# A change to a kernel

A Trainium2 kernel in raw Bass. Each change is traced through the code before it is run; then its result is given, and at the end why.

## The inputs

The reference program's inputs, by name, type and shape:

~~~text
L0_attn_hidden_states: float32 [1, 1024, 256]
L0_attn_q_proj_w: float32 [3072, 256]
L0_attn_kv_a_proj_w: float32 [128, 256]
L0_attn_kv_a_ln_w: float32 [64]
L0_attn_kv_b_proj_w: float32 [4096, 64]
L0_attn_o_proj_w: float32 [256, 2048]
L0_ffn_router_weight: float32 [64, 256]
L0_ffn_gate_up_proj: float32 [64, 256, 192]
L0_ffn_down_proj: float32 [64, 96, 256]
L1_attn_w_f: float32 [256, 256]
L1_attn_w_i: float32 [256, 256]
L1_attn_w_v: float32 [256, 256]
L1_attn_w_q: float32 [256, 256]
L1_attn_w_ro: float32 [256, 256]
L1_attn_w_aux: float32 [256, 256]
L1_attn_w_up: float32 [256, 256]
L1_attn_w_gate: float32 [256, 256]
L1_attn_w_down: float32 [256, 256]
L1_attn_init_state: float32 [256]
L1_ffn_router_w: float32 [256, 8]
L1_ffn_w1: float32 [8, 256, 1024]
L1_ffn_w2: float32 [8, 512, 256]
L1_ffn_w_gate: float32 [256, 1024]
L1_ffn_w_up: float32 [256, 1024]
L1_ffn_w_down: float32 [1024, 256]
~~~

## The kernel

This version passes the check below. Parts that the changes do not touch are left out, as marked.

~~~python
import concourse.bass as bass
from concourse import mybir
from contextlib import ExitStack
P = 128
T, HID = 1024, 256
TILES = T // P
HC = HID // P
HEADS, NOPE, ROPE, VDIM, RANK = 16, 128, 64, 128, 64
QDIM = NOPE + ROPE
PAIRS = HEADS // 2
LN_EPS, RMS_EPS = 1e-5, 1e-6
BANK = 512
MASKED = -1e30
E0, TOP0, CAP, I0 = 64, 8, 128, 96
SLOTS = E0 * CAP
E1, TOP1, I1, SH = 8, 2, 512, 1024
QUAD = 4
# ... lines 18 to 23 stand in the diff
          w_mix, router1, w1, w2, sh_gate, sh_up, sh_down, out):
    f32, f32r, bf16, i32, u32 = (mybir.dt.float32, mybir.dt.float32r, mybir.dt.bfloat16,
                                 mybir.dt.int32, mybir.dt.uint32)
    ALU, ACT, AX = mybir.AluOpType, mybir.ActivationFunctionType, mybir.AxisListType
    ctx = ExitStack()
    with ctx:
        def sb(name, shape, dt=f32):
            return ctx.enter_context(nc.sbuf_tensor(name, shape, dt))
        def sem(name):
            return ctx.enter_context(nc.semaphore(name))
        def carve(area):
            at = [0]
            def cut(*dims):
# ... lines 37 to 39 left out
                piece = area[:, at[0]:at[0] + n]
                at[0] += n
                if len(dims) == 2:
                    piece = piece.rearrange("p (a b) -> p a b", a=dims[0])
                elif len(dims) == 3:
# ... lines 45 to 47 left out
        area1 = sb("area1", [P, HEADS * T])
# ... lines 49 to 53 left out
        ident = sb("ident", [P, P])
        ident_bf = sb("ident_bf", [P, P], bf16)
        causal = sb("causal", [P, P], bf16)
        minus_half = sb("minus_half", [P, TILES])
        x_in = cutA2(TILES, HID)
        prob_rows = [area2[:, 2048 + 1024 * m:3072 + 1024 * m] for m in range(6)] + [
            area4[:, 1024 + 1024 * m:2048 + 1024 * m] for m in range(ROWS_KEPT - 6)]
# ... lines 61 to 63 left out
        xT_hi = sb("xT_hi", [P, HC, T], f32r)
        xT_lo = sb("xT_lo", [P, HC, T], f32r)
        wkv_a = cutA3(HC, P)
        lnw = sb("lnw", [P, RANK])
        wkb = cutA3(HEADS, RANK)
# ... lines 69 to 73 left out
        weff_lo = sb("weff_lo", [P, 2, HC, P], f32r)
        wvo = cutA3(HEADS * HID)
        qT = area1
        q_hi = sb("q_hi", [P, 2, P], f32r)
        q_lo = sb("q_lo", [P, 2, P], f32r)
        q_his = [q_hi[:]] + [weff_hi[:, u] for u in range(2)]
        q_los = [q_lo[:]] + [weff_lo[:, u] for u in range(2)]
        ms = sb("ms", [P, TILES])
        rms = sb("rms", [P, TILES])
# ... lines 83 to 91 stand in the diff
        sgd = sb("sgd", [P, 2, BANK])
        ctxT = sgd
        zeros_bf = sb("zeros_bf", [P, HID], bf16)
        stats = sb("stats", [P, 6])
        mv = sb("mv", [P, 2, 2])
        rstd = sb("rstd", [P, 2])
        x1 = sb("x1", [P, TILES, HID])
        zero_rows = area4[:, 6144 - T:]
        cutB4b = carve(area4[:, 1024:])
        router0 = sb("router0", [P, HC, E0])
        earlier = sb("earlier", [P, P], bf16)
        ones_bf = sb("ones_bf", [P, P], bf16)
        iota_e = sb("iota_e", [P, E0])
        spare = cutB4(TILES, TOP0)
        x1T = sb("x1T", [P, HC, P])
        logits = cutB4(E0)
        left = cutB4(E0)
# ... lines 109 to 111 left out
        chosen = sb("chosen", [P, TILES, E0], bf16)
        chosen_before = sb("chosen_before", [P, TILES, E0], bf16)
        place = cutB4(E0)
        onehot = wkb.rearrange("p h r -> p (h r)")[:, 0:TOP0 * E0].rearrange("p (a b) -> p a b", a=TOP0)
        placed = wkb.rearrange("p h r -> p (h r)")[:, TOP0 * E0:].rearrange("p (a b) -> p a b", a=TOP0)
# ... lines 117 to 148 left out
        x3T_hi, x3T_lo = xT_hi, xT_lo
        shw_hi, shw_lo = (k[:].rearrange("p (u m c n) -> p u m c n", u=2, m=2, c=HC) for k in (kT_hi, kT_lo))
        hs = cutD3(SC, BANK)
        cutE3 = carve(area3[:, TILES * HID + HC * T:])
        xd, xdT = cutE3(2, HID), cutE3(2, HC, P)
        hd, hdT = cutE3(BANK), cutE3(2, BANK)
# ... lines 155 to 177 left out
        result = area1[:, TILES * TOP1 * HID:TILES * (TOP1 + 1) * HID].rearrange("p (t n) -> p t n", t=TILES)
        xd_d = nc.dram_tensor("xd_d", (BLOCKS * P, HID), f32).ap()
        yd_d = nc.dram_tensor("yd_d", (BLOCKS * P, HID), f32).ap()
        xe_d = nc.dram_tensor("xe_d", (SLOTS + T * TOP0, HID), f32).ap()
        ye_d = nc.dram_tensor("ye_d", (SLOTS, HID), f32).ap()
        banks = [ctx.enter_context(nc.psum_tensor(f"scores{u}", [P, 2 * BANK], f32)) for u in range(2)]
        pT = [ctx.enter_context(nc.psum_tensor(f"probsT_ps{u}", [P, BANK], f32)) for u in range(2)]
        misc = ctx.enter_context(nc.psum_tensor("misc_ps", [P, BANK], f32))
# ... lines 186 to 194 stand in the diff
        consts, made = sem("consts"), sem("made")
        x_split, kv_ready, sq_done, keys_done, kT_ps, k_split, lat_split = (
            sem(n) for n in ("x_split", "kv_ready", "sq_done", "keys_done", "kT_ps", "k_split", "lat_split"))
        weff_ps, weff_f32, weff_split, wvo_ps, wvo_done, qT_ps, qT_done = (
            sem(n) for n in ("weff_ps", "weff_f32", "weff_split", "wvo_ps", "wvo_done", "qT_ps", "qT_done"))
        q_half, q_split, scores_ready, max_ready, probs_ready = (
            sem(n) for n in ("q_half", "q_split", "scores_ready", "max_ready", "probs_ready"))
        pT_ps, hi_done, lo_done, ctx_step, ctx_copied, rinv_done, out_ready, out_read = (
            sem(n) for n in ("pT_ps", "hi_done", "lo_done", "ctx_step", "ctx_copied", "rinv_done", "out_ready",
                             "out_read"))
# ... lines 205 to 207 left out
        block = ctx.enter_context(nc.Block())
        zeroed, ld_router0, x1T_psd, x1T_done, logits_done, logits_read, chosen_done, place_done, place_read, send_done = (
            sem(n) for n in ("zeroed", "ld_router0", "x1T_psd", "x1T_done", "logits_done", "logits_read", "chosen_done",
                             "place_done", "place_read", "send_done"))
# ... lines 212 to 238 left out
        rec_ps = [[half[0], half[1], half[2]], [half[3], pT[0], pT[1]]]
        passed = sem("passed")
        shw_half, shw_split, x3T_half, x3T_split = (sem(n) for n in ("shw_half", "shw_split", "x3T_half", "x3T_split"))
        x1_flat = x1[:].rearrange("p t n -> p (t n)")
# ... lines 243 to 274 left out
            return TILES + (t if isinstance(t, int) and t < 2 else 2 * t - 2)
        def rank3(t):
            return TILES + (2 * t + 3 if not isinstance(t, int) or t < TILES - 2 else TILES + t)
        def tile_of(G):
            return G // SETS
        def blocks_to(G):
            q, g = divmod(G, SETS)
            return SETS * q * (q + 1) // 2 + g * (q + 1)
# ... lines 283 to 292 stand in the diff
            for G in range(GROUPS + 2):
                for i in range(QUAD):
                    body(G, i, QUAD * G + i)
        @block.sync
        def _(sp):
            sp.dma_start(xT_in[:], xT.rearrange("(c p) t -> p c t", p=P)).then_inc(ld_xT, 16)
            sp.dma_start(wkv_a[:], wkv_aT.rearrange("(c p) n -> p c n", p=P)).then_inc(ld_kv, 16)
            sp.dma_start(wkb[:], wkv_b.rearrange("(h a p) r -> a p h r", a=2, p=P)[0]).then_inc(ld_head[0], 16)
            sp.dma_start(lnw[:], bass.AP(kv_ln.tensor, 0, [[0, P], [1, RANK]])).then_inc(ld_head[1], 16)
            wq_v = wq.rearrange("(h d) n -> d h n", d=QDIM)
            wr_v = wq_ropeT.rearrange("(c p) (h r) -> p c h r", p=P, h=HEADS)
# ... lines 304 to 322 left out
            sp.dma_start(router0[:], router0T.rearrange("(c p) e -> p c e", p=P)).then_inc(ld_router0, 16)
# ... lines 324 to 344 left out
            sp.wait_ge(pT_ps, blocks_to(GROUPS))
# ... lines 346 to 361 left out
            with sp.Fori(1, E0 // RING) as i:
# ... lines 363 to 365 left out
            sp.wait_ge(ye_ps, E0)
# ... lines 367 to 392 left out
        @block.gpsimd
        def _(pool):
            pool.memset(ident[:], 0.0).then_inc(made, 1)
            pool.memset(causal[:], 0.0).then_inc(made, 1)
# ... lines 397 to 399 left out
            pool.affine_select(out=ident[:], in_=ident[:], compare_op=ALU.not_equal, fill=1.0, base=0,
                               pattern=[[-1, P]], channel_multiplier=1).then_inc(made, 1)
            pool.affine_select(out=causal[:], in_=causal[:], compare_op=ALU.is_ge, fill=MASKED, base=0,
                               pattern=[[-1, P]], channel_multiplier=1).then_inc(made, 1)
            pool.wait_ge(made, 6)
            pool.tensor_copy(ident_bf[:], ident[:]).then_inc(consts, 1)
# ... lines 406 to 412 left out
            pool.iota(iota_e[:], pattern=[[1, E0]], base=0, channel_multiplier=0,
# ... lines 414 to 424 left out
            def split_q(m):
                qt, h = divmod(2 * m, HEADS)
                two = qT[:, h * T:(h + 2) * T].rearrange("p (h t) -> p h t", h=2)[:, :, qt * P:(qt + 1) * P]
                if m >= 3:
                    pool.wait_ge(scores_ready, 2 * (m - 3) + 2)
                pool.tensor_copy(q_his[m % 3], two).then_inc(q_half, 1)
                pool.wait_ge(q_half, m + 1)
                pool.tensor_tensor(q_los[m % 3], two, q_his[m % 3].bitcast(f32), ALU.subtract).then_inc(q_split, 1)
            def rstd_of(k, s=0):
                pool.wait_ge(var_done, k + 1)
                pool.tensor_tensor(rstd[:, s:s + 1], mv[:, s, 1:2], minus_half[:, 0:1], ALU.pow).then_inc(rstd_done, 1)
            def send(t, k):
                pool.wait_ge(send_done, t + 1)
                pool.indirect_dma_start(xe_d, bass.IndirectOffsetOnAxis(send_i[:, t, k:k + 1], 0),
                                        x1[:, t, :], None).then_inc(sent[k % 2], 16)
            pool.wait_ge(qT_done, HEADS)
            for m in range(3):
                split_q(m)
            def pool_slot(G, i, n):
                if n % 2 == 0 and n // 2 + 3 < TILES * PAIRS:
                    split_q(n // 2 + 3)
                t, at = divmod(n - 2 * HEADS, HEADS)
                if t == 0 and at == 0:
# ... lines 448 to 456 stand in the diff
                if first == 0:
                    if past(t, 2):
                        pool.wait_ge(combined, t - 1)
                    pool.sem_inc(passed, 1)
                    pool.tensor_copy(fetch_now[:, u, :], fetch_flat[:, bass.ds(t * TOP0, TOP0)]).then_inc(gath_idx, 1)
                    hold(pool, gath_idx, t + 1)
                for k in range(first, behind):
                    pool.indirect_dma_start(gathered[:, u, k, :], None, ye_d,
# ... lines 465 to 467 left out
            for u in range(RING // 2):
                pool.wait_ge(st_ye[u], 16 * E0 // RING)
# ... lines 470 to 472 left out
            rstd_of(rank2(0), 0)
            fetch(1, 1, part, TOP0)
            def roots_and_rows(t, u):
                if before(t, TILES - 2):
                    fetch(t + 2, u, 0, part)
                if before(t, TILES - 1):
                    rstd_of(rank2(t + 1), 0)
                if before(t, TILES - 2):
                    fetch(t + 2, u, part, TOP0)
                if past(t, 1):
                    rstd_of(rank3(t - 1), 1)
            steps_two(pool, roots_and_rows)
            rstd_of(rank3(TILES - 1), 1)
            pool.wait_ge(slots1_ready, 1)
            for t in range(TILES):
                for k in range(TOP1):
                    pool.indirect_dma_start(xd_d, bass.IndirectOffsetOnAxis(slot1[:, t, k:k + 1], 0),
                                            x1[:, t, :], None).then_inc(sent1, 16)
# ... lines 491 to 496 left out
            for t in range(TILES):
                rstd_of(3 * TILES + t, t % 2)
        @block.scalar
        def _(act):
            act.wait_ge(kv_ready, 1)
            act.activation(sq[:], banks[1][:].rearrange("p (t n) -> p t n", t=TILES)[:, :, 0:RANK],
                           ACT.Square).then_inc(sq_done, 1)
            def weff_copy(h, u):
                act.wait_ge(weff_ps, h + 1)
                act.copy(weff[:, u, :, 0:RANK],
                         pT[u][:, 0:HC * RANK].rearrange("p (c r) -> p c r", c=HC)).then_inc(weff_f32, 1)
            def q_copy(h, u):
                hold(act, qT_ps, h + 1)
                act.activation(qT[:, bass.ds(h * T, T)], banks[u][:], ACT.Copy,
                               scale=float(QDIM) ** -0.5).then_inc(qT_done, 1)
            weff_copy(0, 0)
            weff_copy(1, 1)
            q_copy(0, 0)
            with act.Fori(1, PAIRS) as j:
                weff_copy(2 * j, 0)
                q_copy(2 * j - 1, 1)
                weff_copy(2 * j + 1, 1)
# ... lines 519 to 541 stand in the diff
                    act.wait_ge(out_ready, QUAD * (G - 1))
                act.copy(ctxT[:, G % 2, :], ctx_ps[:]).then_inc(ctx_copied, 1)
            def copy_x1T(t):
# ... lines 545 to 564 stand in the diff
            act.activation(weight[:], weight[:], ACT.Exp).then_inc(exp0, 1)
            def expert_act(e, u):
                b = u % 2
                act.wait_ge(gu_ready, e + 1)
                act.activation(sg[:, b, :], half[b][0:I0, 0:P], ACT.Silu).then_inc(silu_done, 1)
            ye_v = ye_d.rearrange("(e p) n -> p e n", p=P)
            def expert_out(e, u):
                act.wait_ge(ye_ps, e + 1)
                if past(e, RING) and u % 2 == 0:
                    act.wait_ge(st_ye[u // 2], turn(e, u) - 16)
                act.copy(ye[:, u, :], half[2 + u % 2][:, 0:HID]).then_inc(ye_done, 1)
# ... lines 576 to 582 left out
            with act.Fori(1, E0 // RING - 1) as i:
# ... lines 584 to 586 left out
            for e in range(E0 - RING, E0):
                if e + 1 < E0:
                    expert_act(e + 1, (e + 1) % RING)
                expert_out(e, e % RING)
            def copy_x2T(t, u):
                act.wait_ge(x2T_psd, t + 1)
                act.copy(x2T[:, u], x1T_ps_c).then_inc(x2T_done, 1)
                hold(act, x2_done, t + 1)
                act.activation(x1_flat[:, bass.ds(t * HID, HID)], x2[:, u, :], ACT.Copy).then_inc(x2T_done, 1)
# ... lines 596 to 619 left out
            for b in range(2):
                act.wait_ge(x3T_ps, b + 1)
                act.copy(x3T[:, 0, b * BANK:(b + 1) * BANK], half[b]).then_inc(x3T_done, 1)
            def round_weights(n):
# ... lines 624 to 626 left out
                for m, w in enumerate((sh_g, sh_u)):
                    act.copy(shw_hi[:, n % 2, m], w[:, :, k * P:(k + 1) * P]).then_inc(shw_half, 1)
# ... lines 629 to 631 left out
            for b in range(2):
                for c in range(HC):
                    act.copy(x3T_hi[:, c, b * BANK:(b + 1) * BANK],
                             x3T[:, c, b * BANK:(b + 1) * BANK]).then_inc(x3T_half, 1)
# ... lines 636 to 638 left out
            def shared_act(b):
                for n in range(b * SC, (b + 1) * SC):
# ... lines 641 to 643 left out
                    act.activation(sgd[:, n % 2, :], half[n % 2], ACT.Silu).then_inc(gs_silu, 1)
# ... lines 645 to 647 left out
            def block_act(i, u):
# ... lines 649 to 651 left out
                act.activation(sgd[:, u, :], half[2 * u], ACT.Silu).then_inc(sgd_done, 1)
            def block_T(i, u):
# ... lines 654 to 656 left out
                act.copy(xdT[:, u], x1T_ps_c).then_inc(xdT_done, 1)
            def block_out(i, u):
# ... lines 659 to 661 left out
                act.copy(yd[:, u, :], acc[:, 0:HID]).then_inc(yd_done, 1)
# ... lines 663 to 684 left out
        @block.vector
        def _(dve):
            dve.wait_ge(ld_xT, 16)
            dve.tensor_copy(xT_hi[:], xT_in[:]).then_inc(x_split, 1)
            dve.wait_ge(x_split, 1)
            dve.tensor_tensor(xT_lo[:], xT_in[:], xT_hi[:].bitcast(f32), ALU.subtract).then_inc(x_split, 1)
            def split_weff(h, u, i):
# ... lines 692 to 697 left out
                dve.tensor_tensor(weff_lo[:, u], weff[:, u], weff_hi[:, u].bitcast(f32),
                                  ALU.subtract).then_inc(weff_split, 1)
# ... lines 700 to 702 left out
            kv_ps = banks[1][:].rearrange("p (t n) -> p t n", t=TILES)
            dve.wait_ge(sq_done, 1)
            dve.tensor_reduce(ms[:], sq[:], AX.X, ALU.add).then_inc(dve_step, 1)
# ... lines 706 to 715 left out
            dve.wait_ge(kT_ps, 1)
            dve.tensor_copy(kT_hi[:], banks[1][:]).then_inc(k_split, 1)
            dve.wait_ge(k_split, 1)
            dve.tensor_tensor(kT_lo[:], banks[1][:], kT_hi[:].bitcast(f32), ALU.subtract).then_inc(k_split, 1)
            wvo_copy(0)
            with dve.Fori(1, PAIRS) as j:
                split_weff(2 * j, 0, j)
                split_weff(2 * j + 1, 1, j)
# ... lines 724 to 735 stand in the diff
            def add_head(n):
                t, h = divmod(n, HEADS)
                s, k = stat_of(n)
                dve.wait_ge(out_ready, n + 1)
                if h == 0:
                    dve.wait_ge(ld_x, 16)
                    dve.wait_ge(rinv_done, n // QUAD + 1)
                else:
                    dve.wait_ge(out_read, n)
                dve.scalar_tensor_tensor(x1[:, t, :], out_ps, rinv[:, s, k:k + 1], x1[:, t, :] if h else x_in[:, t, :],
                                         ALU.mult, ALU.add).then_inc(out_read, 1)
# ... lines 747 to 752 left out
            def normalise(k, src, dst, s=0):
                dve.wait_ge(rstd_done, k + 1)
                return dve.tensor_scalar(dst, src, mv[:, s, 0:1], rstd[:, s:s + 1], ALU.subtract, ALU.mult)
            def layernorm(k, src, dst, eps):
                variance(k, src, eps)
                return normalise(k, src, dst)
            def attention_variance(t):
                dve.wait_ge(out_read, (t + 1) * HEADS)
                variance(t, x1[:, t, :], LN_EPS)
            def finish_tile(t):
# ... lines 763 to 772 stand in the diff
                link(dve.max(top_v[:, t, :], logits))
                link(dve.max_index(top_i[:, t, :], top_v[:, t, :], logits))
                link(dve.match_replace(left, top_v[:, t, :], logits, -3e38))
                link(dve.tensor_tensor(chosen[:, t, :], logits, left, ALU.not_equal))
                if t + 1 < TILES:
                    link(dve.tensor_tensor(chosen_before[:, t + 1, :], chosen_before[:, t, :], chosen[:, t, :], ALU.add))
                else:
                    dve.sem_inc(route_step, 1)
                dve.tensor_copy(top_f[:, t, :], top_i[:, t, :]).then_inc(chosen_done, 1)
            def assign(t):
                link = chain(dve, route_step, 13 * t + 5)
                dve.wait_ge(place_read, t + 1)
                dve.wait_ge(chosen_done, t + 1)
                shape = [P, TOP0, E0]
# ... lines 787 to 789 left out
                link(dve.tensor_tensor(placed, onehot, place.unsqueeze(1).broadcast_to(shape), ALU.mult))
                yield
                link(dve.tensor_reduce(place8[:, t, :], placed, AX.X, ALU.add))
# ... lines 793 to 795 left out
                link(dve.tensor_tensor(slot_t[:], slot[:, t, :], spare[:, t, :], ALU.subtract))
                link(dve.tensor_tensor(slot_t[:], slot_t[:], valid[:, t, :], ALU.mult))
                link(dve.tensor_copy(fetch_i[:, t, :], slot[:, t, :]))
                dve.tensor_tensor(send_i[:, t, :], slot_t[:], spare[:, t, :], ALU.add).then_inc(send_done, 1)
                yield
            dve.wait_ge(keys_done, TILES + 1)
            dve.wait_ge(qT_ps, HEADS)
            dve.tensor_copy(latent[:, :, 0:RANK], keys[:, :, 0:RANK]).then_inc(lat_split, 1)
            row_max(0)
# ... lines 805 to 841 stand in the diff
            read_place(TILES - 1)
            for part in places[TILES - 1]:
                pass
            link = chain(dve, route_step, 13 * TILES)
            shape = [P, TILES, TOP0]
            dve.tensor_tensor(weight[:], top_v, top_v[:, :, 0:1].broadcast_to(shape), ALU.subtract).then_inc(exp0, 1)
            dve.wait_ge(exp0, 2)
            link(dve.tensor_reduce(wsum[:], weight[:], AX.X, ALU.add))
# ... lines 850 to 852 left out
            def copy_xeT(e, u):
# ... lines 854 to 856 left out
                dve.tensor_copy(xeT[:, u % 2], pT[u % 2][:, 0:HID].rearrange("p (c n) -> p c n", c=HC)).then_inc(xeT_done, 1)
            def gated(e, u):
# ... lines 859 to 861 left out
                dve.tensor_tensor(hT[:, u % 2, :], sg[:, u % 2, :], half[u % 2][0:I0, P:2 * P], ALU.mult).then_inc(h_done, 1)
# ... lines 863 to 868 left out
            with dve.Fori(1, E0 // RING - 1) as i:
# ... lines 870 to 872 left out
            for e in range(E0 - RING, E0):
                if e + 2 < E0:
                    copy_xeT(e + 2, (e + 2) % RING)
                if e + 1 < E0:
# ... lines 877 to 915 left out
            def add_mix(t, u):
# ... lines 917 to 920 left out
                dve.tensor_tensor(y[:], acc[:, 0:HID], x1_flat[:, bass.ds(t * HID, HID)], ALU.add).then_inc(mix_read, 1)
# ... lines 922 to 942 left out
            for b in range(2):
                dve.wait_ge(x3T_ps, b + 3)
                dve.tensor_copy(x3T[:, 1, b * BANK:(b + 1) * BANK], half[2 + b]).then_inc(x3T_done, 1)
            def split_weights(n):
                k = n % SC
                dve.wait_ge(shw_half, 2 * n + 2)
                for m, w in enumerate((sh_g, sh_u)):
                    ins = dve.tensor_tensor(shw_lo[:, n % 2, m], w[:, :, k * P:(k + 1) * P],
                                            shw_hi[:, n % 2, m].bitcast(f32), ALU.subtract)
                ins.then_inc(shw_split, 1)
            def split_x3(b):
                for c in range(HC):
                    part = slice(b * BANK, (b + 1) * BANK)
                    dve.wait_ge(x3T_half, HC * b + c + 1)
                    dve.tensor_tensor(x3T_lo[:, c, part], x3T[:, c, part], x3T_hi[:, c, part].bitcast(f32),
                                      ALU.subtract).then_inc(x3T_split, 1)
            def shared_gated(b, c):
                n = b * SC + c
                dve.wait_ge(gs_silu, n + 1)
                dve.tensor_tensor(hs[:, c, :], sgd[:, n % 2, :], half[2 + n % 2], ALU.mult).then_inc(hs_done, 1)
# ... lines 963 to 977 left out
            dve.tensor_tensor(weight1[:, :, 0:1], tv1[:, :, 1:2], tv1[:, :, 0:1], ALU.subtract).then_inc(tanh1, 1)
# ... lines 979 to 991 left out
            link(dve.tensor_copy(pl1[:], acc[:, 0:(TILES + 1) * E1].rearrange("p (t e) -> p t e", e=E1)))
# ... lines 993 to 995 left out
            link(dve.tensor_reduce(nblk[:], blk_cmp[:], AX.X, ALU.add))
            link(dve.tensor_tensor_scan(blk_end[:], ones_e[:], nblk[:], 0.0, ALU.mult, ALU.add))
            link(dve.tensor_tensor(blk_start[:], blk_end[:], nblk[:], ALU.subtract))
# ... lines 999 to 1003 left out
            link(dve.tensor_reduce(sl1[:], oh1[:], AX.X, ALU.add))
# ... lines 1005 to 1008 left out
            link(dve.tensor_reduce(owner[:], own_cmp[:], AX.X, ALU.add))
# ... lines 1010 to 1013 left out
            def add_shared(t):
                dve.wait_ge(sh_ready, t + 1)
                dve.tensor_tensor(shared[:, t, :], pT[t % 2][:, 0:HID], x1[:, t, :], ALU.add).then_inc(sh_read, 1)
# ... lines 1017 to 1022 left out
            def block_gated(i, u):
# ... lines 1024 to 1026 left out
                dve.tensor_tensor(hd, sgd[:, u, :], half[2 * u + 1], ALU.mult).then_inc(hd_done, 1)
            def block_hT(i, u):
# ... lines 1029 to 1031 left out
                dve.tensor_copy(hdT[:, u, :], pT[u][:]).then_inc(hdT_done, 1)
# ... lines 1033 to 1069 left out
        @block.tensor
        def _(pe):
            def product3(out_ap, lhs, rhs, start, stop):
                (lh, ll), (rh, rl) = lhs, rhs
                pe.matmul(out_ap, lh, rh, start=start, stop=False)
                pe.matmul(out_ap, lh, rl, start=False, stop=False)
                return pe.matmul(out_ap, ll, rh, start=False, stop=stop)
            pe.wait_ge(ld_xT, 16)
            pe.wait_ge(ld_kv, 16)
            for t in range(TILES):
                for c in range(HC):
                    last = pe.matmul(banks[1][:, t * P:(t + 1) * P], xT_in[:, c, t * P:(t + 1) * P], wkv_a[:, c, :],
                                     start=c == 0, stop=c == HC - 1)
            last.then_inc(kv_ready, 1)
            def absorb(h, u, i):
# ... lines 1085 to 1087 left out
                for c in range(HC):
                    last = pe.matmul(pT[u][:, c * RANK:(c + 1) * RANK], wq_h[:, u, c * P:(c + 1) * P],
# ... lines 1090 to 1095 left out
            def project_q(h, u):
# ... lines 1097 to 1099 left out
                for b in range(2):
                    for c in range(HC):
                        last = product3(banks[u][:, b * BANK:(b + 1) * BANK],
                                        (weff_hi[:, u, c, :], weff_lo[:, u, c, :]),
                                        (xT_hi[:, c, b * BANK:(b + 1) * BANK], xT_lo[:, c, b * BANK:(b + 1) * BANK]),
# ... lines 1105 to 1112 left out
            for t in range(TILES):
                last = pe.transpose(banks[1][:, t * P:(t + 1) * P], keys[:, t, :], ident[:])
            last.then_inc(kT_ps, 1)
            pe.wait_ge(k_split, 2)
            with pe.Fori(1, PAIRS) as j:
                absorb(2 * j, 0, j)
                project_q(2 * j - 1, 1)
                absorb(2 * j + 1, 1, j)
                project_q(2 * j, 0)
            project_q(HEADS - 1, 1)
# ... lines 1123 to 1150 stand in the diff
                pe.wait_ge(hi_done, b + 1)
                if k == 0:
                    if G:
# ... lines 1154 to 1162 stand in the diff
                if n:
                    pe.wait_ge(out_read, n)
                h = n % HEADS
                pe.matmul(out_ps, ctxT[:, G % 2, i * P:(i + 1) * P], wvo[:, h * HID:(h + 1) * HID],
# ... lines 1167 to 1216 stand in the diff
            route(TILES - 1)
            pe.wait_ge(logits_read, TILES)
            count_places(TILES - 1)
            def transpose_rows(e, u):
                pe.wait_ge(ld_xe[u // 2], turn(e, u))
                if past(e, 2):
                    pe.wait_ge(xeT_done, e - 1)
                for c in range(HC):
                    last = pe.transpose(pT[u % 2][:, c * P:(c + 1) * P], xe[:, u, c * P:(c + 1) * P], ident[:])
                last.then_inc(xeT_ps, 1)
            def gate_up(e, u):
# ... lines 1228 to 1232 left out
                for part in range(2):
                    for c in range(HC):
                        last = pe.matmul(half[b][0:I0, part * P:(part + 1) * P],
# ... lines 1236 to 1238 left out
            def down(e, u):
# ... lines 1240 to 1244 left out
                pe.matmul(half[2 + b][:, 0:HID], hT[:, b, :], dn_w[:, u, :], start=True, stop=True).then_inc(ye_ps, 1)
# ... lines 1246 to 1252 left out
            with pe.Fori(1, E0 // RING - 1) as i:
# ... lines 1254 to 1257 left out
            for e in range(E0 - RING, E0):
                if e + 2 < E0:
                    transpose_rows(e + 2, (e + 2) % RING)
                if e + 1 < E0:
                    gate_up(e + 1, (e + 1) % RING)
                down(e, e % RING)
            def transpose_x2(t, u):
                pe.wait_ge(x2_done, t + 1)
                for c in range(HC):
                    last = pe.transpose(misc[:, c * P:(c + 1) * P], x2[:, u, c * P:(c + 1) * P], ident[:])
                last.then_inc(x2T_psd, 1)
            def project(t, u, part):
                bank = rec_ps[u][part]
                for m in range(2):
                    for r in range(HC):
                        o = m * HC * P + r * P
                        for c in range(HC):
                            last = pe.matmul(bank[:, o:o + P], w_c[:, 2 * part + m, c, r * P:(r + 1) * P],
                                             x2T[:, u, c, :], start=c == 0, stop=c == HC - 1)
                last.then_inc((fi_ready, vq_ready, ug_ready)[part], 1)
            def mix(t, u):
# ... lines 1279 to 1282 left out
                for m, src in enumerate((readout, local)):
                    for c in range(HC):
                        last = pe.matmul(acc[:, 0:HID], src[:, u, c, :], wo_c[:, m, c, :], start=m + c == 0,
# ... lines 1286 to 1288 left out
            pe.wait_ge(ye_done, E0)
# ... lines 1290 to 1304 left out
            for c in range(HC):
                for t in range(TILES):
                    last = pe.transpose(half[2 * c + t // 4][:, t % 4 * P:(t % 4 + 1) * P],
                                        x1[:, t, c * P:(c + 1) * P], ident[:])
# ... lines 1309 to 1318 left out
            def shared_in(b, k):
# ... lines 1320 to 1325 left out
                block = slice(b * BANK, (b + 1) * BANK)
                for m, bank in enumerate((half[n % 2], half[2 + n % 2])):
                    for c in range(HC):
                        last = product3(bank, (shw_hi[:, n % 2, m, c, :], shw_lo[:, n % 2, m, c, :]),
                                        (x3T_hi[:, c, block], x3T_lo[:, c, block]), c == 0, c == HC - 1)
                last.then_inc(gs_ready, 1)
            def shared_out(b):
                pe.wait_ge(hs_done, (b + 1) * SC)
                for q in range(4):
                    if 4 * b + q >= 2:
                        pe.wait_ge(sh_read, 4 * b + q - 1)
                    for k in range(SC):
                        last = pe.matmul(pT[q % 2][:, 0:HID], hs[:, k, q * P:(q + 1) * P], sh_d[:, k, :],
# ... lines 1339 to 1344 left out
            pe.matmul(acc[:, 0:n], ones_bf[:], cb1[:, 0:TILES, :].rearrange("p t e -> p (t e)"), start=True, stop=False)
            pe.matmul(acc[:, 0:n], earlier[:], ch1[:].rearrange("p t e -> p (t e)"), start=False, stop=True)
            pe.matmul(acc[:, n:n + E1], ones_bf[:], cb1[:, TILES, :], start=True, stop=True).then_inc(pl1_ready, 1)
# ... lines 1348 to 1350 left out
            def block_T(i, u):
# ... lines 1352 to 1354 left out
                for c in range(HC):
                    last = pe.transpose(misc[:, c * P:(c + 1) * P], xd[:, u, c * P:(c + 1) * P], ident[:])
# ... lines 1357 to 1359 left out
            def block_in(i, u):
# ... lines 1361 to 1365 left out
                for part in range(2):
                    for c in range(HC):
                        last = pe.matmul(half[2 * u + part], xdT[:, u, c, :],
# ... lines 1369 to 1371 left out
            def block_hT(i, u):
# ... lines 1373 to 1375 left out
                for c in range(I1 // P):
                    last = pe.transpose(pT[u][:, c * P:(c + 1) * P], hd[:, c * P:(c + 1) * P], ident[:])
                last.then_inc(hdT_ps, 1)
            def block_out(i, u):
# ... lines 1380 to 1384 left out
                for c in range(I1 // P):
                    last = pe.matmul(acc[:, 0:HID], hdT[:, u, c * P:(c + 1) * P],
# ... lines 1387 to 1414 left out
def kernel(**inputs):
# ... lines 1416 to 1422 left out
    laid_out = {
# ... lines 1424 to 1426 left out
        "wq_ropeT": wq.reshape(HEADS, QDIM, HID)[:, NOPE:].transpose(2, 0, 1).reshape(HID, HEADS * ROPE),
# ... lines 1428 to 1454 left out
~~~

## The check

Each version is built for the chip and then run in the instruction-level simulator with its race detector on. The run must end, and the outputs must be finite and agree with the reference within bounds. A version can fail by a data race, a semaphore race, a deadlock, NaN or inf, wrong values, a read of memory that it has not written, or a refusal by the build. The simulator fills memory that was never written with NaN and refuses most reads of bytes that still belong to an earlier tile.

## Change 1, to the kernel above

~~~diff
--- before.py
+++ after.py
@@ -18,6 +18,7 @@
 SETS = HEADS // QUAD
 GROUPS = TILES * SETS
 ROWS_KEPT = 10
+SHORT = 64
 BLOCKS = T * TOP1 // P + E1 - 1
 ZEROINGS = SLOTS // T + -(-BLOCKS * P // (T // 2))
 def build(nc, x, xT, wq, wq_ropeT, wkv_aT, kv_ln, wkv_b, woT, router0T, gate_up0, down0, w_in, init_state,
@@ -83,9 +84,9 @@
         latent = xT_hi[:, 1].rearrange("p (t r) -> p t r", t=TILES)
         kT_hi = sb("kT_hi", [P, T], f32r)
         kT_lo = sb("kT_lo", [P, T], f32r)
-        neg_max = sb("neg_max", [P, 2])
-        pT_hi = [xT_hi[:, 0, u * BANK:(u + 1) * BANK] for u in range(2)]
-        pT_lo = [xT_lo[:, 0, u * BANK:(u + 1) * BANK] for u in range(2)]
+        neg_max = sb("neg_max", [P, 4])
+        pT_hi = [xT_hi[:, 0, 0:BANK], xT_hi[:, 0, BANK:], xT_lo[:, 1, 0:BANK]]
+        pT_lo = [xT_lo[:, 0, 0:BANK], xT_lo[:, 0, BANK:], xT_lo[:, 1, BANK:]]
         rsum = sb("rsum", [P, 3, QUAD])
         rinv = sb("rinv", [P, 3, QUAD])
         y = sb("y", [P, HID])
@@ -186,9 +187,6 @@
         acc = ctx.enter_context(nc.psum_tensor("acc_ps", [P, BANK], f32))
         ctx_ps = misc
         out_ps = acc[:, 0:HID]
-        x1T_ps = acc[:, HID:2 * HID]
-        place_ps = acc[:, HID:HID + E0]
-        logits_ps = acc[:, HID:HID + E0]
         half = [banks[u][:, b * BANK:(b + 1) * BANK] for u in range(2) for b in range(2)]
         ld_x, ld_xT, ld_kv = (sem(n) for n in ("ld_x", "ld_xT", "ld_kv"))
         ld_head = [sem(f"ld_head{u}") for u in range(2)]
@@ -283,10 +281,46 @@
         def steps_at(G, place):
             if not 0 <= G < GROUPS:
                 return []
-            n = tile_of(G) + 1
-            return [k for k in range(n + 1) if k * 8 // (n + 1) == place]
+            n = tile_of(G) + 3
+            return [k for k in range(n) if k * 8 // n == place]
+        def blocks_at(G, place):
+            return [blocks_to(G) + k for k in steps_at(G, place) if k <= tile_of(G)]
+        route_places = {(2, 6): "rows", (3, 0): "logits", (3, 4): "place"}
+        def route_at(G, place):
+            return route_places.get((G % SETS, place)) if SETS + 2 <= G < GROUPS else None
+        tenants = []
+        for G in range(GROUPS + 1):
+            for spot in range(8):
+                if route_at(G, spot):
+                    tenants.append((route_at(G, spot), tile_of(G) - 1))
+                tenants += [("block", b) for b in blocks_at(G - 1, spot)]
+        tenants += [(what, TILES - 1) for what in route_places.values()]
+        def seat(what, n):
+            return tenants.index((what, n))
+        def seat_of(what, n):
+            return pT[seat(what, n) % 2]
         def row_of(n):
+            if n < SHORT:
+                return prob_rows[n % 20 // 2][:, n % 2 * BANK:(n % 2 + 1) * BANK]
             return prob_rows[n % ROWS_KEPT]
+        def row_before(n):
+            if n < SHORT:
+                return n - 20
+            if n < SHORT + ROWS_KEPT:
+                return max(m for m in range(SHORT) if m % 20 // 2 == n % ROWS_KEPT)
+            return n - ROWS_KEPT
+        def score_bank(n):
+            if n < SHORT:
+                return half[n % 4]
+            return banks[n % 2][:]
+        def heads_before(n):
+            if n < SHORT:
+                return n - 3
+            return SHORT - 2 * (SHORT + 1 - n) if n < SHORT + 2 else n - 1
+        def heads_at(n):
+            if n + 4 < SHORT:
+                return [n + 4]
+            return [n + 2] if SHORT <= n + 2 < TILES * HEADS else []
         def stat_of(n):
             return n // QUAD % 3, n % QUAD
         def head_slots(body):
@@ -448,9 +482,10 @@
                     pool.wait_ge(zeroed, 16 * ZEROINGS)
                 if 0 <= t < TILES - 1 and (t < TILES - 2 and at % 2 or t == TILES - 2 and at < TOP0):
                     send(t, at // 2 if t < TILES - 2 else at)
-                if G >= SETS + 1 and G % SETS == 1 and i == QUAD - 1:
+                if SETS + 2 <= G < GROUPS and (G % SETS, i) == (2, 0):
                     rstd_of(tile_of(G) - 1)
             head_slots(pool_slot)
+            rstd_of(TILES - 1)
             for k in range(TOP0):
                 send(TILES - 1, k)
             def fetch(t, u, first, behind):
@@ -519,23 +554,22 @@
                 q_copy(2 * j, 0)
             q_copy(HEADS - 1, 1)
             def exp_probs(n):
-                qt, u = n // HEADS, n % 2
-                L = (qt + 1) * P
+                L = (n // HEADS + 1) * P
                 act.wait_ge(max_ready, n + 1)
-                if n == 2:
+                if n == 4:
                     act.wait_ge(lat_split, 2)
-                if n >= ROWS_KEPT:
-                    act.wait_ge(pT_ps, blocks_to((n - ROWS_KEPT) // QUAD + 1))
+                if row_before(n) >= 0:
+                    act.wait_ge(pT_ps, blocks_to(row_before(n) // QUAD + 1))
                 if n >= 3 * QUAD:
                     act.wait_ge(rinv_done, n // QUAD - 2)
                 s, k = stat_of(n)
-                act.activation(row_of(n)[:, 0:L], banks[u][:, 0:L], ACT.Exp, bias=neg_max[:, u:u + 1],
+                act.activation(row_of(n)[:, 0:L], score_bank(n)[:, 0:L], ACT.Exp, bias=neg_max[:, n % 4:n % 4 + 1],
                                accum_out=rsum[:, s, k:k + 1]).then_inc(probs_ready, 1)
             def copy_hi(b):
                 act.wait_ge(pT_ps, b + 1)
-                if b >= 2:
-                    act.wait_ge(ctx_step, b - 1)
-                act.activation(pT_hi[b % 2], pT[b % 2][:], ACT.Copy).then_inc(hi_done, 1)
+                if b >= 3:
+                    act.wait_ge(ctx_step, b - 2)
+                act.activation(pT_hi[b % 3], seat_of("block", b)[:], ACT.Copy).then_inc(hi_done, 1)
             def copy_ctx(G):
                 act.wait_ge(ctx_step, blocks_to(G + 1))
                 if G >= 2:
@@ -545,20 +579,19 @@
                 act.wait_ge(x1T_psd, t + 1)
                 if t:
                     act.wait_ge(logits_done, t)
-                act.copy(x1T[:], x1T_ps.rearrange("p (c n) -> p c n", c=HC)).then_inc(x1T_done, 1)
-            exp_probs(0)
-            exp_probs(1)
+                act.copy(x1T[:], seat_of("rows", t)[:, 0:HID].rearrange("p (c n) -> p c n", c=HC)).then_inc(x1T_done, 1)
+            for n in range(4):
+                exp_probs(n)
             def act_slot(G, i, n):
                 for place in (2 * i, 2 * i + 1):
-                    for k in steps_at(G - 1, place):
-                        if k <= tile_of(G - 1):
-                            copy_hi(blocks_to(G - 1) + k)
+                    if route_at(G, place) == "rows":
+                        copy_x1T(tile_of(G) - 1)
+                    for b in blocks_at(G - 1, place):
+                        copy_hi(b)
                 if i == QUAD - 1 and 0 <= G - 1 < GROUPS:
                     copy_ctx(G - 1)
-                if n + 2 < TILES * HEADS:
-                    exp_probs(n + 2)
-                if G >= SETS + 2 and G % SETS == 2 and i == 2:
-                    copy_x1T(tile_of(G) - 1)
+                for m in heads_at(n):
+                    exp_probs(m)
             head_slots(act_slot)
             copy_x1T(TILES - 1)
             act.wait_ge(exp0, 1)
@@ -724,12 +757,13 @@
                 wvo_copy(j)
             def row_max(n):
                 dve.wait_ge(scores_ready, n + 1)
-                dve.tensor_reduce(neg_max[:, n % 2:n % 2 + 1], banks[n % 2][:, 0:(n // HEADS + 1) * P], AX.X, ALU.max,
+                dve.tensor_reduce(neg_max[:, n % 4:n % 4 + 1], score_bank(n)[:, 0:(n // HEADS + 1) * P], AX.X, ALU.max,
                                   negate=True).then_inc(max_ready, 1)
             def copy_lo(b):
                 dve.wait_ge(pT_ps, b + 1)
                 dve.wait_ge(hi_done, b + 1)
-                dve.tensor_tensor(pT_lo[b % 2], pT[b % 2][:], pT_hi[b % 2].bitcast(f32), ALU.subtract).then_inc(lo_done, 1)
+                dve.tensor_tensor(pT_lo[b % 3], seat_of("block", b)[:], pT_hi[b % 3].bitcast(f32),
+                                  ALU.subtract).then_inc(lo_done, 1)
             def invert(G):
                 dve.wait_ge(probs_ready, QUAD * (G + 1))
                 dve.reciprocal(rinv[:, G % 3, :], rsum[:, G % 3, :]).then_inc(rinv_done, 1)
@@ -763,10 +797,10 @@
                 normalise(t, x1[:, t, :], x1[:, t, :]).then_inc(x1_done, 1)
             def read_place(t):
                 dve.wait_ge(place_done, t + 1)
-                dve.tensor_copy(place, place_ps).then_inc(place_read, 1)
+                dve.tensor_copy(place, seat_of("place", t)[:, 0:E0]).then_inc(place_read, 1)
             def read_logits(t):
                 dve.wait_ge(logits_done, t + 1)
-                dve.tensor_copy(logits, logits_ps).then_inc(logits_read, 1)
+                dve.tensor_copy(logits, seat_of("logits", t)[:, 0:E0]).then_inc(logits_read, 1)
             def choose(t):
                 link = chain(dve, route_step, 13 * t)
                 dve.wait_ge(logits_read, t + 1)
@@ -805,37 +839,39 @@
             dve.wait_ge(lat_split, 1)
             dve.tensor_tensor(latent[:, :, RANK:], keys[:, :, 0:RANK], latent[:, :, 0:RANK].bitcast(f32),
                               ALU.subtract).then_inc(lat_split, 1)
-            row_max(1)
+            for n in range(1, 4):
+                row_max(n)
             places = [assign(t) for t in range(TILES)]
             def dve_slot(G, i, n):
-                for k in steps_at(G - 1, 2 * i):
-                    if k <= tile_of(G - 1):
-                        copy_lo(blocks_to(G - 1) + k)
-                if n + 2 < TILES * HEADS:
-                    row_max(n + 2)
-                for k in steps_at(G - 1, 2 * i + 1):
-                    if k <= tile_of(G - 1):
-                        copy_lo(blocks_to(G - 1) + k)
+                behind = n - 1 - 2 * QUAD
+                if 0 <= behind < TILES * HEADS:
+                    add_head(behind)
+                t, at = tile_of(G) - 1, (G % SETS, i)
+                if SETS + 2 <= G < GROUPS:
+                    if at == (2, 0):
+                        attention_variance(t)
+                    if at == (2, 2):
+                        finish_tile(t)
+                    if at == (3, 0):
+                        read_logits(t)
+                    if at == (3, 2):
+                        read_place(t)
+                for b in blocks_at(G - 1, 2 * i):
+                    copy_lo(b)
+                for m in heads_at(n):
+                    row_max(m)
+                for b in blocks_at(G - 1, 2 * i + 1):
+                    copy_lo(b)
                 if i == 1 and 0 <= G - 1 < GROUPS:
                     invert(G - 1)
-                t = tile_of(G) - 1
-                if t >= 0 and (G % SETS, i) == (2, 3):
-                    read_logits(t)
-                if t >= 0 and (G % SETS, i) == (3, 1):
-                    read_place(t)
-                if 0 <= G - 2 < GROUPS:
-                    add_head(QUAD * (G - 2) + i)
-                if t < 0:
-                    return
-                if (G % SETS, i) == (1, QUAD - 1):
-                    attention_variance(t)
-                if (G % SETS, i) == (2, 0):
-                    finish_tile(t)
-                if (G % SETS, i) == (2, QUAD - 1):
-                    choose(t)
-                if G % SETS == 3 and i in (1, 2):
-                    next(places[t])
+                if SETS + 2 <= G < GROUPS:
+                    if at == (3, 0):
+                        choose(t)
+                    if at in ((3, 2), (3, 3)):
+                        next(places[t])
             head_slots(dve_slot)
+            add_head(TILES * HEADS - 1)
+            attention_variance(TILES - 1)
             finish_tile(TILES - 1)
             read_logits(TILES - 1)
             choose(TILES - 1)
@@ -1123,28 +1159,40 @@
             pe.wait_ge(weff_f32, HEADS)
             pe.wait_ge(wvo_done, PAIRS)
             def scores(n):
-                qt, u = n // HEADS, n % 2
+                bank = score_bank(n)
                 pe.wait_ge(q_split, n // 2 + 1)
-                if n >= 2:
-                    pe.wait_ge(probs_ready, n - 1)
-                q = q_his[n // 2 % 3][:, u, :], q_los[n // 2 % 3][:, u, :]
-                L = (qt + 1) * P
+                if heads_before(n) > 0:
+                    pe.wait_ge(probs_ready, heads_before(n))
+                q = q_his[n // 2 % 3][:, n % 2, :], q_los[n // 2 % 3][:, n % 2, :]
+                L = (n // HEADS + 1) * P
                 for b in range(0, L, BANK):
                     w = min(BANK, L - b)
                     diag = b + w == L
-                    last = product3(banks[u][:, b:b + w], q, (kT_hi[:, b:b + w], kT_lo[:, b:b + w]), True, not diag)
+                    last = product3(bank[:, b:b + w], q, (kT_hi[:, b:b + w], kT_lo[:, b:b + w]), True, not diag)
                     if diag:
-                        last = pe.matmul(banks[u][:, L - P:L], ident_bf[:], causal[:], start=False, stop=True)
+                        last = pe.matmul(bank[:, L - P:L], ident_bf[:], causal[:], start=False, stop=True)
                 last.then_inc(scores_ready, 1)
+            def take_seat(what, n):
+                at = seat(what, n) - 2
+                if at < 0:
+                    return
+                before_it, k = tenants[at]
+                if before_it == "block":
+                    pe.wait_ge(hi_done, k + 1)
+                    pe.wait_ge(lo_done, k + 1)
+                elif before_it == "rows":
+                    pe.wait_ge(x1T_done, k + 1)
+                elif before_it == "logits":
+                    pe.wait_ge(logits_read, k + 1)
+                else:
+                    pe.wait_ge(place_read, k + 1)
             def transpose_probs(G, k):
                 b = blocks_to(G) + k
                 pe.wait_ge(probs_ready, QUAD * (G + 1))
-                if b >= 2:
-                    pe.wait_ge(hi_done, b - 1)
-                    pe.wait_ge(lo_done, b - 1)
+                take_seat("block", b)
                 for i in range(QUAD):
-                    last = pe.transpose(pT[b % 2][:, i * P:(i + 1) * P], row_of(QUAD * G + i)[:, k * P:(k + 1) * P],
-                                        ident[:])
+                    last = pe.transpose(seat_of("block", b)[:, i * P:(i + 1) * P],
+                                        row_of(QUAD * G + i)[:, k * P:(k + 1) * P], ident[:])
                 last.then_inc(pT_ps, 1)
             def context(G, k):
                 b = blocks_to(G) + k
@@ -1154,9 +1202,9 @@
                         pe.wait_ge(ctx_copied, G)
                     else:
                         pe.wait_ge(lat_split, 2)
-                pe.matmul(ctx_ps[:], latent[:, k, :], pT_hi[b % 2], start=k == 0, stop=False)
+                pe.matmul(ctx_ps[:], latent[:, k, :], pT_hi[b % 3], start=k == 0, stop=False)
                 pe.wait_ge(lo_done, b + 1)
-                pe.matmul(ctx_ps[:], latent[:, k, :], pT_lo[b % 2], start=False, stop=k == tile_of(G)).then_inc(ctx_step, 1)
+                pe.matmul(ctx_ps[:], latent[:, k, :], pT_lo[b % 3], start=False, stop=k == tile_of(G)).then_inc(ctx_step, 1)
             def output(n):
                 G, i = divmod(n, QUAD)
                 pe.wait_ge(ctx_copied, G + 1)
@@ -1167,50 +1215,45 @@
                           start=True, stop=True).then_inc(out_ready, 1)
             def transpose_x1(t):
                 pe.wait_ge(x1_done, t + 1)
+                take_seat("rows", t)
                 for c in range(HC):
-                    last = pe.transpose(x1T_ps[:, c * P:(c + 1) * P], x1[:, t, c * P:(c + 1) * P], ident[:])
+                    last = pe.transpose(seat_of("rows", t)[:, c * P:(c + 1) * P], x1[:, t, c * P:(c + 1) * P], ident[:])
                 last.then_inc(x1T_psd, 1)
             def route(t):
                 pe.wait_ge(ld_router0, 16)
                 pe.wait_ge(x1T_done, t + 1)
+                take_seat("logits", t)
                 for c in range(HC):
-                    last = pe.matmul(logits_ps, x1T[:, c, :], router0[:, c, :], start=c == 0, stop=c == HC - 1)
+                    last = pe.matmul(seat_of("logits", t)[:, 0:E0], x1T[:, c, :], router0[:, c, :], start=c == 0, stop=c == HC - 1)
                 last.then_inc(logits_done, 1)
             def count_places(t):
                 pe.wait_ge(chosen_done, t + 1)
+                take_seat("place", t)
+                place_ps = seat_of("place", t)[:, 0:E0]
                 pe.matmul(place_ps, ones_bf[:], chosen_before[:, t, :], start=True, stop=False)
                 pe.matmul(place_ps, earlier[:], chosen[:, t, :], start=False, stop=True).then_inc(place_done, 1)
             pe.wait_ge(qT_done, HEADS)
-            scores(0)
-            scores(1)
+            for n in range(4):
+                scores(n)
             def steps(G, place):
-                for k in steps_at(G, place):
-                    if k <= tile_of(G):
-                        transpose_probs(G, k)
-                    if k:
-                        context(G, k - 1)
+                what = route_at(G, place)
+                if what == "rows":
+                    transpose_x1(tile_of(G) - 1)
+                elif what == "logits":
+                    route(tile_of(G) - 1)
+                elif what == "place":
+                    count_places(tile_of(G) - 1)
+                for k in steps_at(G - 1, place):
+                    if k <= tile_of(G - 1):
+                        transpose_probs(G - 1, k)
+                    if k >= 2:
+                        context(G - 1, k - 2)
             def pe_slot(G, i, n):
-                t = tile_of(G) - 1
-                g = G % SETS
-                if t >= 0 and (g, i) in ((2, 2), (2, 3), (3, 1)):
-                    pe.wait_ge(out_read, QUAD * (G - 2) + i)
-                    if (g, i) == (2, 2):
-                        transpose_x1(t)
-                    elif (g, i) == (2, 3):
-                        route(t)
-                    else:
-                        count_places(t)
-                steps(G - 1, 2 * i)
-                if n + 2 < TILES * HEADS:
-                    scores(n + 2)
-                steps(G - 1, 2 * i + 1)
+                steps(G, 2 * i)
+                for m in heads_at(n):
+                    scores(m)
+                steps(G, 2 * i + 1)
                 if 0 <= G - 2 < GROUPS:
-                    if t >= 0 and (g, i) == (2, 2):
-                        pe.wait_ge(x1T_done, t + 1)
-                    if t >= 0 and (g, i) == (2, 3):
-                        pe.wait_ge(logits_read, t + 1)
-                    if t >= 0 and (g, i) == (3, 1):
-                        pe.wait_ge(place_read, t + 1)
                     output(QUAD * (G - 2) + i)
             head_slots(pe_slot)
             transpose_x1(TILES - 1)
~~~

### Trace

1. Hunks in order.
- `SHORT = 64`: heads 0 to 63, tiles 0 to 3.
- `neg_max` grows to 4 columns; `pT_hi`/`pT_lo` get a third pair in `xT_lo[:, 1]`.
- The `x1T_ps`, `place_ps`, `logits_ps` views of `acc` go.
- Helpers: `steps_at` with tile+3 steps, `tenants`/`seat`, half-width rows, four score banks, `heads_at`.
- Pool: `rstd_of` moves to slot (2,0), one more after the slots.
- ACT: `exp_probs`, `copy_hi` modulo 3, `copy_x1T` from a seat at place 6.
- DVE: `row_max`, `copy_lo`, reads from seats, `add_head` one slot later.
- PE: `scores`, `take_seat`, contexts two steps behind, routing inside `steps`.

2. Is every head scored once? Four come before the slots. `n + 4 < SHORT` gives 4 to 63 at n = 0 to 59; n = 60, 61 give nothing (62 and 63 are below SHORT); n = 62 gives 64, n = 63 gives 65, n = 125 gives 127. PE, DVE and ACT all use `heads_at`, so the orders agree.

3. Score banks. Head 4 takes `half[0]` and waits `probs_ready` ≥ 1, so exp(0) is done. Head 64 takes `banks[0]`, last used by 60 and 61: `64 - 2*(65-64)` = 62 exps, enough. Head 65 waits 64, covering 62 and 63. Head 66 waits 65, covering 64. Width is at most 512 for n < 64, so each product stays in its bank, and the causal matmul lands inside columns the start matmul has just opened. `neg_max[:, n % 4]` is rewritten only after `scores_ready`, behind exp(n-4) by those same waits.

4. Probability rows. Head n < 64 uses half a row, reused every 20 heads; `row_before` = n-20. Head 64 uses `prob_rows[4]`: the last short users are 48 and 49, the maximum is 49, group 12. Head 70 uses row 0: 61, group 15. Head 71: 63. Head 72: 45. Head 74: 64. Each waits `pT_ps` for the whole group. exp(70) is issued in slot 68 (G = 17), and group 15 is transposed at G = 16, so no cycle; exp(74) at G = 18 needs group 16, transposed at G = 17.

5. The wait on `lat_split` moves from head 2 to head 4. Does an early exp overwrite `keys`? The old wait guarded the first write to `prob_rows[2]`. Now heads 0 and 1 write row 0, heads 2 and 3 row 1, and head 4 is first in row 2. Which cut holds `keys` is left out; the printed code shows only that the guarded row index is unchanged. Heads 0 to 3 also touch columns 512 to 639 of rows 0 and 1 earlier than before; the tenant of those bytes is in the left-out cuts. ACT reaches them after `q_copy(HEADS - 1, 1)`. DVE issues both `lat_split` increments before `row_max(1)`, so there is no cycle.

6. Third buffer pair. `xT_lo[:, 1]` was read by `project_q`. `copy_hi(2)` waits `pT_ps` ≥ 3, issued on PE after `qT_done` ≥ HEADS, and ACT's `q_copy` waited `qT_ps`; those reads are over. `copy_hi(b)` waits `ctx_step` ≥ b-2, so context b-3, the last reader of slot b%3, is finished; `copy_lo` inherits this through `hi_done`. Does PE get there? At step k it transposes b and earlier ran context k-3, which is block b-3 in the same group. At a group's end the two extra steps drain the rest: tile 7 has 10 steps at places 0,0,1,2,3,4,4,5,6,7, with contexts 6 and 7 at places 6 and 7.

7. Seats. `tenants` lists route then blocks of G-1 per place; `steps` does exactly that. Route entries are t = 0 to 6 at G = 6,7 to 30,31; three more for t = 7 follow. That is 144 blocks plus 21, so final rows, logits, place are indices 165, 166, 167: seats 1, 0, 1. `take_seat` waits the tenant two before on its reader: both copies for a block, `x1T_done`, `logits_read` or `place_read`. ACT and DVE on one block are ordered by `hi_done`. The Trainium skill's PSUM page says two engines on the same bank and quadrant at once collide; each bank has one tenant with ordered accesses, so none meet. A later tenant's start matmul clears only bits of a bank already read.

8. First and last seats. Indices 0 and 1 return early; `weff_f32` ≥ HEADS and `wvo_done` ≥ PAIRS precede. After the slots, expert 0 writes `pT[0]` behind `pe.wait_ge(logits_read, TILES)`. Expert 1 writes `pT[1]`, which held place 7: DVE reads it before `assign(7)` raises `send_done`, pool sends wait for that, and the rows return through `ld_xe`. SP's wait lines between are left out; the order holds if SP waits there for the sends before it fetches the rows.

9. The routing chain by slots, t = 0. `output(15)` is at PE slot 23; `add_head(15)` at n = 24, slot (6,0), then `attention_variance(0)` on `out_read` ≥ 16. Pool's `rstd_of(0)` is in slot (6,0), `finish_tile` in (6,2), PE rows at (6, place 6), ACT copy there too. Logits at (7,0), `read_logits` early and `choose` late in that slot, place at (7, place 4) on `chosen_done`, `read_place` in (7,2), two `next` calls at (7,2) and (7,3). Pool's first send is n = 33, after n = 31. All edges point back. `copy_x1T(t)` waits `logits_done` ≥ t, which protects `x1T`.

10. `add_head` later by a slot: is PE starved? `output(n)` at slot n+8 waits `out_read` ≥ n from `add_head(n-1)`, at the start of DVE slot n+8, itself waiting on PE slot n+7. No cycle. Slots reach n = 135, so `behind` reaches 126, and `add_head(127)` follows. `invert(G)` at n = 4G+5 reuses slot G-3, whose last reader is at n = 4G. A new group's `rinv` read sits behind `out_read` of an `add_head` issued after that `invert`; for h = 0 `rinv_done` is waited directly.

11. Pool: `split_q` at slot n waits `scores_ready` ≥ n+2, met by PE slot n-3; PE slot n needs pair n//2+2, made in pool slot n-2 or before the slots. `rstd_of` order stays 0 to 7, and the eighth follows the slots, before the tile-7 sends that need it.

12. Names: `x1T_ps_c` is read later, its definition left out; PE transposes its data into `misc`, so it cannot be the removed `acc` view. Operands keep their dtypes, and DVE still takes one PSUM input in `copy_lo`.

13. Weighing: no fault found. The riskiest new access is routing output placed in the `pT` banks, closed by `take_seat` and the matching `tenants` order; next is the earlier upper-half row write, whose old tenant is not printed. The forecast is a pass.

Verdict before the run: it passes the check (chance of passing: 86 in 100).

### Result

The version passed the check. It also gave the right result on a Trainium2 chip.

## Why change 1 passed

A near version deadlocked:

~~~text
DeadlockException: Deadlock detected!
simulate(): machine quiescent with 15 timeline(s) still parked — deadlock:
  Core 0: PE waits for DVE, DVE waits for PE.
  The program has branches, so an instruction said to be still to come may never run.
  Core 0: PE is stuck at I-6276 (Matmult, kernel.py:1194): logits_read (Sem146) is 1 and must be >= 2. DVE I-3262 (TensorCopy, kernel.py:803) would add 1, but comes 4 instructions after I-3256, where DVE is stuck; 6 more instructions would add to it.
[cut]
~~~

From that version to this one:

~~~diff
--- before.py
+++ after.py
@@ -848,11 +848,13 @@
                     add_head(behind)
                 t, at = tile_of(G) - 1, (G % SETS, i)
-                if SETS + 2 <= G <= GROUPS + 2:
+                if SETS + 2 <= G < GROUPS:
                     if at == (2, 0):
                         attention_variance(t)
                     if at == (2, 2):
                         finish_tile(t)
-                    if at == (3, 1):
+                    if at == (3, 0):
                         read_logits(t)
+                    if at == (3, 2):
+                        read_place(t)
                 for b in blocks_at(G - 1, 2 * i):
                     copy_lo(b)
@@ -864,8 +866,6 @@
                     invert(G - 1)
                 if SETS + 2 <= G < GROUPS:
-                    if at == (3, 1):
+                    if at == (3, 0):
                         choose(t)
-                    if at == (3, 2):
-                        read_place(t)
                     if at in ((3, 2), (3, 3)):
                         next(places[t])
~~~

The tightest place is who empties a routing seat. `take_seat` makes PE wait on the reader of the tenant two before, so where that tenant is logits or place, which DVE reads, DVE must issue that read ahead of any `copy_lo` that needs PE to go on.

Take t = 1, G = 11. Logits sit at place 0. Group 10 has 5 steps at places 0, 1, 3, 4, 6; its blocks 18, 19, 20 fall at 0, 1, 3. Block 19 is two tenants after the logits, so its transpose needs `logits_read` ≥ 2.

The near version called `read_logits` at `at == (3, 1)`. DVE slot (3,0) ends with `copy_lo(19)`, which waits `pT_ps` ≥ 20: likely DVE's halt at I-3256. PE at I-6276 shows `logits_read` at 1. Tile 0 escapes: group 6 has blocks at places 0 and 2, and the second falls in slot 1, after the read there.

Here `if at == (3, 0):` `read_logits(t)` stands before both `copy_lo` loops. `read_place` at (3,2) likewise moved ahead of them; left late, it would have blocked at G = 23, where group 22 has blocks at places 4 and 5 (not run). The rule comes from the code; the message confirms the cycle.

The trace in hindsight. The forecast was right, but the deciding order was not worked out. Step 9 has the right slots, "`read_logits` early", yet never sets them against the `copy_lo` that would block.

Step 13's "closed by `take_seat` and the matching `tenants` order" covers only overwriting, not progress: the near version's differing lines leave both alone, and it deadlocked. The DVE call order is what prevents the cycle.

Step 11's "met by PE slot n-3" fails from n = 64: `scores(n+1)` is then issued at slot n-1. "PE slot n needs pair n//2+2" also fails there: it is n//2+1. No cycle follows.

Steps 5, 8 and 12 rested partly on left-out lines; the pass shows no fault there in the simulator, and the chip gave right results.

To carry over. When tenants of different kinds share alternating PSUM banks, list, per slot, which reader frees the bank for each later tenant, and check that the reading engine issues that read before any wait on the later tenant. Test several tile sizes, since tile 0 here was safe and tile 1 was not.
